# A change to a kernel

A Trainium2 kernel in raw Bass. Each change is traced through the code before it is run; then its result is given, and at the end why.

## The kernel

This version passes the check below. Parts that the changes do not touch are left out, as marked.

~~~python
from contextlib import ExitStack
import concourse.bass as bass
from concourse import mybir
F32 = mybir.dt.float32
F32R = mybir.dt.float32r
ALU = mybir.AluOpType
ACT = mybir.ActivationFunctionType
AX = mybir.AxisListType
P = 128
BANK = 512
EPS = 1e-5
HALF_ROOT = -0.5
E_BASE = 2.718281828459045
def build(nc, x, ctx_in, w_q, w_kv, w_out, gamma, beta, w_g, b_g, w_1, b_1, w_3, b_3, w_2, b_2, out):
    B, S, D = x.shape
    M = ctx_in.shape[1]
    INNER = w_q.shape[1]
    DH = 64
    H = INNER // DH
    PAIRS = H // 2
    E = w_1.shape[0]
    FF = w_1.shape[2]
    FC = FF // P
    T = B * S // P
    TB = S // P
    HM = H * M
    CH = -(-HM // P)
    N = B * S
    SCALE = DH ** -0.5
    assert D == P and TB * P == BANK and E == 8
    ctx = ExitStack()
    with ctx:
        def sb(name, shape, dt=F32):
            return ctx.enter_context(nc.sbuf_tensor(name, shape, dt))
        def sem(name):
            return ctx.enter_context(nc.semaphore(name))
        psum = ctx.enter_context(nc.psum_tensor("psum", [P, 8, BANK], F32))
        ident = sb("ident", [P, P])
# ... lines 39 to 43 left out
        wkv_sb = sb("wkv_sb", [P, 2 * INNER])
        wout_sb = sb("wout_sb", [P, PAIRS, P])
        wg_sb = sb("wg_sb", [P, E])
        bg_sb = sb("bg_sb", [P, E])
        VECS = 2 * E * FC + E + 2
        vec_rows = sb("vec_rows", [VECS, P])
        vecs = sb("vecs", [P, VECS])
        b13T = vecs[:, 0:2 * E * FC].rearrange("p (a n) -> p a n", a=2)
        b2T = vecs[:, 2 * E * FC:2 * E * FC + E]
        gamma_sb = vecs[:, VECS - 2:VECS - 1]
        beta_sb = vecs[:, VECS - 1:VECS]
        ctxT = sb("ctxT", [P, B * M])
        wqT = sb("wqT", [P, PAIRS, P])
        kT = sb("kT", [P, PAIRS, B * M])
        vT = sb("vT", [P, PAIRS, B * M])
        g_hi = sb("g_hi", [P, B, HM], F32R)
        g_lo = sb("g_lo", [P, B, HM], F32R)
        voT = sb("voT", [P, B, HM])
        vo = sb("vo", [P, B, CH, P])
# ... lines 63 to 65 left out
        xn = sb("xn", [P, T, P])
        xnT = sb("xnT", [P, T, P])
        xn_hi = sb("xn_hi", [P, T, P], F32R)
        xn_lo = sb("xn_lo", [P, T, P], F32R)
        NP_ = 4
        prob = sb("prob", [P, NP_, HM])
        probT = sb("probT", [P, 2, CH, P])
        negmax = sb("negmax", [P, T, H])
        rowsum = sb("rowsum", [P, T, H])
        x2 = sb("x2", [P, T, P])
        xf = sb("xf", [P, T, P])
        xfT = sb("xfT", [P, N])
        xf_hi = sb("xf_hi", [P, N], F32R)
        xf_lo = sb("xf_lo", [P, N], F32R)
        lg = sb("lg", [P, TB, E])
        pr = sb("pr", [P, TB, E])
# ... lines 82 to 90 left out
        comb_dram = nc.dram_tensor("comb_scratch", [E, N], F32, kind="Internal")
# ... lines 92 to 96 left out
        HB = 4
# ... lines 98 to 102 left out
        ld = {n: sem("ld_" + n) for n in ("x0", "x1", "ctx", "wq", "wk", "wv", "wout", "router", "vecs")}
# ... lines 104 to 106 left out
        pre_mm = sem("pre_mm")
        pre_act = sem("pre_act")
        pre_dve = sem("pre_dve")
        ln_stat = sem("ln_stat")
        ln_mv = sem("ln_mv")
        ln_pool = sem("ln_pool")
        ln_out = sem("ln_out")
        xn_split = sem("xn_split")
        s_mm = sem("s_mm")
        s_dve = sem("s_dve")
        s_sub = sem("s_sub")
        s_exp = sem("s_exp")
        s_rcp = sem("s_rcp")
        s_norm = sem("s_norm")
        t_used = sem("t_used")
        st_mm = sem("st_mm")
        st_free = sem("st_free")
        pv_mm = sem("pv_mm")
        x2_ok = sem("x2_ok")
        xf_hi_ok = sem("xf_hi_ok")
        xf_lo_ok = sem("xf_lo_ok")
        r_act = sem("r_act")
        r_exp1 = sem("r_exp1")
        r_dve = sem("r_dve")
        r_pr = sem("r_pr")
# ... lines 132 to 152 left out
        PER = BANK // (B * M)
        kv_groups = [range(i, min(i + PER, PAIRS)) for i in range(0, PAIRS, PER)]
        h_groups = [(par, g) for g in kv_groups for par in range(2)]
        def head_cols(a, b, par, g):
            return a[:, b, :].rearrange("p (k two m) -> p two k m", two=2, m=M)[:, par, g.start:g.stop, :]
        def bank_heads(bank, b, g):
            return bank[:, 0:len(g) * B * M].rearrange("p (h b m) -> p h b m", b=B, m=M)[:, :, b, :]
        plan = [("ctxT", 0)] + [("kT", i) for i in range(len(kv_groups))] + [("wqT", i) for i in range(PAIRS // 4)]
        plan += [("g", i) for i in range(len(h_groups))] + [("vT", i) for i in range(len(kv_groups))] + [("vecs", 0)]
        plan += [("voT", i) for i in range(len(h_groups))]
        emptied_by = {"ctxT": "a", "vecs": "a", "wqT": "a", "kT": "a", "vT": "a", "g": "ad", "voT": "a"}
        PB = 8
        def empties(n, who):
            return sum(who in emptied_by[k] for k, _ in plan[:n + 1])
        place = {key: n for n, key in enumerate(plan)}
        ROUTE_AT = {T - 3: "xfT", T - 2: "logits"}
        FIRST_ORDER = [(0, 0), (1, 0), (2, 0), (0, 1), (1, 1), (2, 1), (3, 0), (3, 1)]
        FIRST_DONE = [1 + max(j for j, (c, _) in enumerate(FIRST_ORDER) if c == k) for k in range(FC)]
        LAG_T = 3
        ORDER = [(j // 2, j % 2) for j in range(2 * FC)]
        stage = [("xnT", b) for b in range(B)]
        vo_groups = [(b, range(i, min(i + 4, CH))) for b in range(B) for i in range(0, CH, 4)]
        stage += [("vo", i) for i in range(len(vo_groups))]
        pt_groups = [range(i, min(i + 4, CH)) for i in range(0, CH, 4)]
        for t in range(T):
            stage += [("pT", t, i) for i in range(len(pt_groups))] + [("y", t)]
# ... lines 179 to 181 left out
        slot = {key: n for n, key in enumerate(stage)}
        def stage_bank(key):
            return psum[:, 6 + slot[key] % 2, :]
        def rows(c):
            return min(P, HM - c * P)
        RANKED = 2 + 2 * TB
# ... lines 188 to 202 left out
            def load_expert(e):
                for c in range(FC):
                    cols = slice(c * P, (c + 1) * P)
                    if not isinstance(e, int) or e > 0:
                        sp.wait_ge(w_split, FC * e + (c + 1 - FC))
                    sp.dma_start(w_raw[:, c, 0, :], w_1[bass.ds(e, 1), :, cols].rearrange("a k n -> (a k) n")).then_inc(raw_ok[c], 16)
                    sp.dma_start(w_raw[:, c, 1, :], w_3[bass.ds(e, 1), :, cols].rearrange("a k n -> (a k) n")).then_inc(raw_ok[c], 16)
                    sp.dma_start(w_raw[:, c, 2, :], w_2[bass.ds(e, 1), cols, :].rearrange("a k n -> (a k) n")).then_inc(raw_ok[c], 16)
# ... lines 211 to 227 left out
        def _(pool):
# ... lines 229 to 240 left out
            def rstd_step(tiles):
                n = groups[0]
                groups[0] += 1
                pool.wait_ge(ln_mv, TB * (n + 1))
                pool.tensor_scalar(rstd[:, tiles], mv[:, tiles, 1], EPS, None, ALU.add).then_inc(ln_pool, 1)
                pool.wait_ge(ln_pool, 2 * n + 1)
                pool.tensor_tensor(rstd[:, tiles], rstd[:, tiles], neg_half[:, tiles], ALU.pow).then_inc(ln_pool, 1)
            first, second = slice(0, TB), slice(TB, T)
            for tiles in (first, second, first, second):
                rstd_step(tiles)
            def lo_part(e, c):
                pool.wait_ge(hi_w, FC * e + (c + 1))
                pool.tensor_tensor(w_lo[:, c, :, :], w_raw[:, c, :, :], w_hi[:, c, :, :].bitcast(F32),
                                   ALU.subtract).then_inc(w_split, 1)
            for b in range(B):
                half = slice(b * TB, (b + 1) * TB)
                pool.wait_ge(st_free, slot[("xnT", b)] + 1)
                pool.tensor_scalar(xn_hi[:, half, :], xnT[:, half, :], 1.0, 1.0, ALU.mult, ALU.mult).then_inc(xn_split, 1)
            for c in range(FC):
                lo_part(0, c)
            def add_x(t):
                pool.wait_ge(st_free, slot[("y", t)] + 1)
                pool.tensor_tensor(x2[:, t, :], x_sb[:, t, :], xf[:, t, :], ALU.add).then_inc(x2_ok, 1)
            for t in range(T):
                pool.wait_ge(s_rcp, t + 1)
                pool.tensor_tensor(prob[:, t % NP_, :].rearrange("p (h m) -> p h m", h=H),
                                   prob[:, t % NP_, :].rearrange("p (h m) -> p h m", h=H),
                                   rowsum[:, t, :].rearrange("p (h o) -> p h o", o=1).broadcast_to([P, H, M]),
                                   ALU.mult).then_inc(s_norm, 1)
                if t >= LAG_T:
                    add_x(t - LAG_T)
            add_x(T - LAG_T)
            rstd_step(first)
            for t in range(T - LAG_T + 1, T):
                add_x(t)
                if t == T - 2:
                    pool.wait_ge(st_free, slot[("xfT", 0)] + 1)
                    pool.tensor_scalar(xf_hi[:, 0:BANK], xfT[:, 0:BANK], 1.0, 1.0, ALU.mult, ALU.mult).then_inc(xf_hi_ok, 1)
            rstd_step(second)
            pool.wait_ge(st_free, slot[("xfT", 1)] + 1)
            pool.tensor_scalar(xf_hi[:, BANK:N], xfT[:, BANK:N], 1.0, 1.0, ALU.mult, ALU.mult).then_inc(xf_hi_ok, 1)
            pool.wait_ge(r_pr, 2)
            pool.tensor_tensor(expo[1][:, :, :], euler[:, :, :], expo[1][:, :, :], ALU.pow).then_inc(r_exp1, 1)
            pool.wait_ge(acc_z, 1)
            pool.sem_inc(acc_ok, 2)
            def accumulate(e):
                for b in range(B):
                    pool.wait_ge(y_used, 2 * e + (b + 3))
                    pool.wait_ge(acc_ok, 2 * e + (b + 1))
                    pool.tensor_tensor(acc[:, b, :], acc[:, b, :], y_c[:, b, :], ALU.add).then_inc(acc_ok, 1)
# ... lines 291 to 303 left out
        def _(act):
# ... lines 305 to 307 left out
            for n, (kind, i) in enumerate(plan):
                bank = psum[:, n % PB, :]
                act.wait_ge(pre_mm, n + 1)
                if kind == "ctxT":
                    ins = act.activation(ctxT[:, :], bank[:, 0:B * M], ACT.Copy)
                elif kind == "vecs":
                    ins = act.activation(vecs[:, :], bank[:, 0:VECS], ACT.Copy)
                elif kind == "wqT":
                    ins = act.activation(wqT[:, 4 * i:4 * i + 4, :], bank.rearrange("p (a d) -> p a d", d=P), ACT.Copy)
                elif kind in ("kT", "vT"):
                    g = kv_groups[i]
                    ins = act.activation((kT if kind == "kT" else vT)[:, g.start:g.stop, :],
                                         bank[:, 0:len(g) * B * M].rearrange("p (a m) -> p a m", a=len(g)), ACT.Copy)
                else:
                    par, g = h_groups[i]
                    dst, scale = (g_hi, SCALE) if kind == "g" else (voT, 1.0)
                    for b in range(B):
                        ins = act.activation(head_cols(dst, b, par, g), bank_heads(bank, b, g), ACT.Copy, scale=scale)
                ins.then_inc(pre_act, 1)
            act.wait_ge(pre_act, len(plan))
            for b in range(B):
                act.wait_ge(st_mm, slot[("xnT", b)] + 1)
                act.activation(xnT[:, TB * b:TB * b + TB, :], stage_bank(("xnT", b)).rearrange("p (a d) -> p a d", d=P),
                               ACT.Identity, scale=gamma_sb, bias=beta_sb).then_inc(st_free, 1)
            def logits_of(b):
                return stage_bank(("logits", b))[:, 0:TB * E].rearrange("p (t e) -> p t e", e=E)
            def w_hi_part(e, c, past=None):
                act.wait_ge(raw_ok[c], 48 * e + 48)
                if past is not None:
                    act.wait_ge(g2_ok, HB + past)
                elif not isinstance(e, int) or e > 0:
                    act.wait_ge(g2_ok, HB + 2 * FC * e + (2 * c + 2 - 2 * FC))
                act.activation(w_hi[:, c, :, :], w_raw[:, c, :, :], ACT.Copy).then_inc(hi_w, 1)
            def empty_stage(key, dst, src):
                act.wait_ge(st_mm, slot[key] + 1)
                act.activation(dst, src, ACT.Copy).then_inc(st_free, 1)
            def exps(t):
                act.wait_ge(s_sub, t + 1)
                act.activation(prob[:, t % NP_, :], prob[:, t % NP_, :], ACT.Exp).then_inc(s_exp, 1)
            exps(0)
            for i, (b, g) in enumerate(vo_groups):
                act.wait_ge(st_mm, slot[("vo", i)] + 1)
                full = [c for c in g if rows(c) == P]
                src = stage_bank(("vo", i)).rearrange("p (a d) -> p a d", d=P)
                ins = act.activation(vo[:, b, full[0]:full[-1] + 1, :], src[:, 0:len(full), :], ACT.Copy)
                if len(full) < len(g):
                    c = g[-1]
                    ins = act.activation(vo[0:rows(c), b, c, :], src[0:rows(c), len(full), :], ACT.Copy)
                ins.then_inc(st_free, 1)
            exps(1)
            for c in range(FC):
                w_hi_part(0, c)
            exps(2)
            for t in range(T):
                for i, g in enumerate(pt_groups):
                    if i == len(pt_groups) - 1 and t + LAG_T < T:
                        exps(t + LAG_T)
                    act.wait_ge(st_mm, slot[("pT", t, i)] + 1)
                    if i == 0 and t >= 2:
                        act.wait_ge(st_mm, slot[("y", t - 2)] + 1)
                    full = [c for c in g if rows(c) == P]
                    src = stage_bank(("pT", t, i)).rearrange("p (a d) -> p a d", d=P)
                    ins = act.activation(probT[:, t % 2, full[0]:full[-1] + 1, :], src[:, 0:len(full), :], ACT.Copy)
                    if len(full) < len(g):
                        c = g[-1]
                        ins = act.activation(probT[0:rows(c), t % 2, c, :], src[0:rows(c), len(full), :], ACT.Copy)
                    ins.then_inc(st_free, 1)
                empty_stage(("y", t), xf[:, t, :], stage_bank(("y", t))[:, 0:P])
                if t in ROUTE_AT:
                    if ROUTE_AT[t] == "logits":
                        empty_stage(("logits", 0), lg[:, :, :], logits_of(0))
                        act.wait_ge(r_pr, 1)
                        act.activation(pr[:, :, :], pr[:, :, :], ACT.Exp).then_inc(r_act, 1)
                    else:
                        empty_stage(("xfT", 0), xfT[:, 0:BANK], stage_bank(("xfT", 0)))
            act.preload_act_table(ACT.Silu)
            def experts(e, first, last):
                if not first:
                    hi_part(2 * FC * e - 1, (2 * FC - 1) % HB)
                act.activation(b1_now[:, :], b13T[:, 0, bass.ds(FC * e, FC)], ACT.Copy).then_inc(b1_ok, 1)
                for j, (c, _) in enumerate(FIRST_ORDER if first else ORDER):
                    u = 2 * FC * e + j
                    act.wait_ge(g1a, u + 1)
                    act.wait_ge(gate_ok, u + 1)
                    if j == 0:
                        act.wait_ge(b1_ok, e + 1)
                    act.activation(silu[:, j % 2, :], psum[:, j % 2, :], ACT.Silu,
                                   bias=b1_now[:, c:c + 1]).then_inc(silu_ok, 1)
                    if j > 0:
                        hi_part(u - 1, (j - 1) % HB)
                    if first and j == 1:
                        empty_stage(("xfT", 1), xfT[:, BANK:N], stage_bank(("xfT", 1)))
                    elif first and j == 2:
                        empty_stage(("logits", 1), logit[1][:, :, :], logits_of(1))
                    elif first and j in (4, 6):
                        b = (j - 4) // 2
                        empty_stage(("combT", b), combT[:, b * BANK:(b + 1) * BANK], stage_bank(("combT", b))[0:E, :])
                    if j in (1, 3) and not first:
                        w_hi_part(e, FC // 2 + j // 2)
                    elif j in (5, 7) and not last:
                        w_hi_part(e + 1, j // 2 - FC // 2, past=(FIRST_DONE[j // 2 - FC // 2] if first else None))
            def hi_part(u, slot_h):
                act.wait_ge(gate_ok, u + 3)
                act.wait_ge(g2_ok, u + 1)
                act.activation(h_hi[:, slot_h, :], h[:, slot_h % 2, :], ACT.Copy).then_inc(hhi_ok, 1)
# ... lines 413 to 418 left out
        def _(dve):
            def copy_bank(n, kind, i):
                bank = psum[:, n % PB, :]
                dve.wait_ge(pre_mm, n + 1)
                par, g = h_groups[i]
                dve.wait_ge(pre_act, empties(n, "a"))
                for b in range(B):
                    ins = dve.scalar_tensor_tensor(
                        out=head_cols(g_lo, b, par, g), in0=bank_heads(bank, b, g), scalar=SCALE,
                        in1=head_cols(g_hi, b, par, g).bitcast(F32), op0=ALU.mult, op1=ALU.subtract)
                ins.then_inc(pre_dve, 1)
            stat, normed = [0], [0]
            def ln_stats(src, tiles):
                for t in tiles:
                    dve.bn_stats(stats[:, t, :], src[:, t, :]).then_inc(ln_stat, 1)
                    stat[0] += 1
                for k, t in enumerate(tiles):
                    dve.wait_ge(ln_stat, stat[0] - len(tiles) + k + 1)
                    dve.bn_aggr(mv[:, t, :], stats[:, t, :]).then_inc(ln_mv, 1)
            def ln_apply(n, src, dst, tiles):
                dve.wait_ge(ln_pool, 2 * n + 2)
                for t in tiles:
                    dve.tensor_scalar(dst[:, t, :], src[:, t, :], mv[:, t, 0:1], rstd[:, t:t + 1],
                                      ALU.subtract, ALU.mult).then_inc(ln_out, 1)
# ... lines 443 to 450 left out
            ln_apply(1, x_sb, xn, second)
            dve.wait_ge(ln_out, 2 * TB)
            ln_stats(xn, second)
            ln_apply(2, xn, xn, first)
            ln_apply(3, xn, xn, second)
            for n, (kind, i) in enumerate(plan):
                if kind == "g":
                    copy_bank(n, kind, i)
            for b in range(B):
                half = slice(b * TB, (b + 1) * TB)
                dve.wait_ge(xn_split, b + 1)
                dve.tensor_tensor(xn_lo[:, half, :], xnT[:, half, :], xn_hi[:, half, :].bitcast(F32),
                                  ALU.subtract).then_inc(s_dve, 1)
            def scores(t):
                return psum[:, 3 * (t % 2):3 * (t % 2) + 3, :].rearrange("p a n -> p (a n)")[:, 0:HM].rearrange("p (h m) -> p h m", h=H)
            def heads(t):
                return prob[:, t % NP_, :].rearrange("p (h m) -> p h m", h=H)
            chain = [B]
            def sums(t):
                dve.wait_ge(s_exp, t + 1)
                dve.tensor_reduce(rowsum[:, t, :], heads(t), AX.X, ALU.add).then_inc(s_dve, 1)
                chain[0] += 1
                dve.wait_ge(s_dve, chain[0])
                dve.reciprocal(rowsum[:, t, :], rowsum[:, t, :]).then_inc(s_rcp, 1)
            for t in range(T):
                dve.wait_ge(s_mm, t + 1)
                dve.tensor_reduce(negmax[:, t, :], scores(t), AX.X, ALU.max, negate=True).then_inc(s_dve, 1)
                chain[0] += 1
                dve.wait_ge(s_dve, chain[0])
                if t >= NP_:
                    dve.wait_ge(st_mm, slot[("pT", t - NP_, len(pt_groups) - 1)] + 1)
                dve.tensor_tensor(heads(t), scores(t),
                                  negmax[:, t, :].rearrange("p (h o) -> p h o", o=1).broadcast_to([P, H, M]),
                                  ALU.add).then_inc(s_sub, 1)
                if t >= 1:
                    sums(t - 1)
                if t - LAG_T - 1 >= 0:
                    dve.wait_ge(x2_ok, t - LAG_T)
                    ln_stats(x2, [t - LAG_T - 1])
            sums(T - 1)
            dve.wait_ge(ld["router"], 32)
            dve.wait_ge(const_ok, 4)
            route = [0]
            def link(ins):
                ins.then_inc(r_dve, 1)
                route[0] += 1
                dve.wait_ge(r_dve, route[0])
            def over_e(a):
                return a.rearrange("p (t o) -> p t o", o=1).broadcast_to([P, TB, E])
            def xf_lo_part(b):
                half = slice(b * BANK, (b + 1) * BANK)
                dve.wait_ge(xf_hi_ok, b + 1)
                dve.tensor_tensor(xf_lo[:, half], xfT[:, half], xf_hi[:, half].bitcast(F32), ALU.subtract).then_inc(xf_lo_ok, 1)
            def shift_logits(b):
                lgb = logit[b]
                dve.wait_ge(st_free, slot[("logits", b)] + 1)
                link(dve.tensor_tensor(lgb[:, :, :], lgb[:, :, :],
                                       bg_sb[:, :].rearrange("p (o e) -> p o e", o=1).broadcast_to([P, TB, E]), ALU.add))
                link(dve.tensor_reduce(red[:, :], lgb[:, :, :], AX.X, ALU.max))
                dve.tensor_tensor(expo[b][:, :, :], lgb[:, :, :], over_e(red[:, :]), ALU.subtract).then_inc(r_pr, 1)
            def rank_logits(b):
                lgb = logit[b]
                for t in range(TB):
                    other = lgb[:, t, :].rearrange("p (o e) -> p o e", o=1).broadcast_to([P, E, E])
                    me = lgb[:, t, :].rearrange("p (e o) -> p e o", o=1).broadcast_to([P, E, E])
                    dve.tensor_tensor(cmp_a[:, t * E:(t + 1) * E, :], other, me, ALU.is_gt).then_inc(r_dve, 1)
                    dve.tensor_tensor(cmp_b[:, t * E:(t + 1) * E, :], other, me, ALU.is_equal).then_inc(r_dve, 1)
                    route[0] += 2
                dve.wait_ge(r_dve, route[0])
                low4 = lower[:, :, :].rearrange("p e f -> p (e f)").rearrange("p (o n) -> p o n", o=1).broadcast_to([P, TB, E * E])
                b4 = cmp_b[:, :, :].rearrange("p (t e) f -> p t (e f)", t=TB)
                link(dve.tensor_tensor(b4, b4, low4, ALU.mult))
                link(dve.tensor_tensor(cmp_a[:, :, :], cmp_a[:, :, :], cmp_b[:, :, :], ALU.add))
                link(dve.tensor_reduce(rank[:, :, :].rearrange("p t e -> p (t e)"), cmp_a[:, :, :], AX.X, ALU.add))
                link(dve.tensor_scalar(rank[:, :, :], rank[:, :, :], 2.0, None, ALU.is_lt))
            def combine_weights(b):
                prb = expo[b]
                dve.wait_ge(r_exp1 if b else r_act, 1)
                link(dve.tensor_reduce(red[:, :], prb[:, :, :], AX.X, ALU.add))
                link(dve.reciprocal(red[:, :], red[:, :]))
                link(dve.tensor_tensor(prb[:, :, :], prb[:, :, :], over_e(red[:, :]), ALU.mult))
                link(dve.tensor_tensor(prb[:, :, :], prb[:, :, :], rank[:, :, :], ALU.mult))
                link(dve.tensor_reduce(red[:, :], prb[:, :, :], AX.X, ALU.add))
                link(dve.tensor_scalar(red[:, :], red[:, :], 1e-6, None, ALU.add))
                link(dve.reciprocal(red[:, :], red[:, :]))
                dve.tensor_tensor(comb[:, b * TB:(b + 1) * TB, :], prb[:, :, :], over_e(red[:, :]), ALU.mult).then_inc(comb_ok, 1)
            ln_apply(4, x2, xf, first)
            for t in range(T - LAG_T - 1, T - LAG_T + 1):
                dve.wait_ge(x2_ok, t + 1)
                ln_stats(x2, [t])
            xf_lo_part(0)
            shift_logits(0)
            rank_logits(0)
            combine_weights(0)
            for t in range(T - LAG_T + 1, T):
                dve.wait_ge(x2_ok, t + 1)
                ln_stats(x2, [t])
            dve.sem_inc(gate_ok, 2)
            dve.sem_inc(y_used, 2)
            def lo_part(u, j):
                dve.wait_ge(hhi_ok, u + 1)
                dve.tensor_tensor(h_lo[:, j % HB, :], h[:, j % 2, :], h_hi[:, j % HB, :].bitcast(F32),
                                  ALU.subtract).then_inc(hlo_ok, 1)
            def combine(e, b):
                dve.wait_ge(g2_ok, 2 * FC * e + (HB + 2 * FC - 1 + b))
                dve.wait_ge(acc_ok, 2 * e + (b + 1))
                dve.scalar_tensor_tensor(out=y_c[:, b, :], in0=psum[:, 4 + b, :], scalar=b2T[:, bass.ds(e, 1)],
                                         in1=cb[:, bass.ds(e, 1), b * BANK:(b + 1) * BANK].rearrange("p a n -> p (a n)"),
                                         op0=ALU.add, op1=ALU.mult).then_inc(y_used, 1)
            def gate(e, j, c):
                u = 2 * FC * e + j
                if not isinstance(u, int) or u >= 2:
                    dve.wait_ge(hlo_ok, u - 1)
                dve.wait_ge(g1b, u + 1)
                dve.wait_ge(silu_ok, u + 1)
                dve.scalar_tensor_tensor(out=h[:, j % 2, :], in0=psum[:, 2 + j % 2, :],
                                         scalar=b13T[:, 1, bass.ds(FC * e + c, 1)], in1=silu[:, j % 2, :],
                                         op0=ALU.add, op1=ALU.mult).then_inc(gate_ok, 1)
            def experts(e, first):
                between = {0: lambda: ln_apply(5, x2, xf, second), 1: lambda: xf_lo_part(1), 2: lambda: shift_logits(1),
                           3: lambda: rank_logits(1), 4: lambda: combine_weights(1)} if first else {}
                for j, (c, _) in enumerate(FIRST_ORDER if first else ORDER):
                    gate(e, j, c)
                    if j > 0 or not first:
                        lo_part(2 * FC * e + j - 1, (j - 1) % HB)
                    if j in between:
                        between[j]()
                    if 0 < j <= B and not first:
                        combine(e - 1, j - 1)
# ... lines 580 to 594 left out
        def _(pe):
            def mm3(dst, w_h, w_l, m_h, m_l):
                pe.matmul(dst, w_h, m_h, start=True, stop=False)
                pe.matmul(dst, w_l, m_h, start=False, stop=False)
                return pe.matmul(dst, w_h, m_l, start=False, stop=True)
            pe.wait_ge(ident_ok, 1)
            def open_pre(n):
                if n >= PB:
                    for who, s in (("a", pre_act), ("d", pre_dve)):
                        if who in emptied_by[plan[n - PB][0]]:
                            pe.wait_ge(s, empties(n - PB, who))
                return psum[:, n % PB, :]
            def both_parities(banks, g, done, left, right):
                for k, pair in enumerate(g):
                    for par in range(2):
                        r = slice(DH * par, DH * par + DH)
                        ins = pe.matmul(banks[par][:, k * B * M:(k + 1) * B * M], left[r, pair, :], right[r, pair, :],
                                        start=True, stop=True)
                        if k == len(g) - 1:
                            ins.then_inc(done, 1)
            for n, (kind, i) in enumerate(plan):
                if kind in ("g", "voT"):
                    par, g = h_groups[i]
                    if i == 0 and kind == "g":
                        pe.wait_ge(pre_act, empties(place[("wqT", PAIRS // 4 - 1)], "a"))
                    elif i == 0:
                        pe.wait_ge(ld["wout"], 16)
                        pe.wait_ge(pre_act, empties(place[("vT", len(kv_groups) - 1)], "a"))
                    if par == 0:
                        both_parities([open_pre(n), open_pre(n + 1)], g, pre_mm, *((wqT, kT) if kind == "g" else (wout_sb, vT)))
                    continue
                bank = open_pre(n)
                if kind == "ctxT":
                    pe.wait_ge(ld["ctx"], 16)
                    for b in range(B):
                        ins = pe.transpose(bank[:, b * M:(b + 1) * M], ctx_sb[:, b, :], ident[0:M, 0:M])
# ... lines 631 to 633 left out
                elif kind == "wqT":
                    if i == 0:
                        pe.wait_ge(ld["wq"], 16)
                    for k in range(4):
                        pair = 4 * i + k
                        ins = pe.transpose(bank[:, k * P:(k + 1) * P], wq_sb[:, pair * P:(pair + 1) * P], ident[:, :])
                else:
                    if i == 0:
                        pe.wait_ge(ld["wk" if kind == "kT" else "wv"], 16)
                        pe.wait_ge(pre_act, 1)
                    base = 0 if kind == "kT" else INNER
                    for k, pair in enumerate(kv_groups[i]):
                        ins = pe.matmul(bank[:, k * B * M:(k + 1) * B * M], wkv_sb[:, base + pair * P:base + (pair + 1) * P],
                                        ctxT[:, :], start=True, stop=True)
                ins.then_inc(pre_mm, 1)
            def score_mm(t):
                b = t // TB
                if t % TB == 0:
                    pe.wait_ge(s_dve, b + 1)
                if t >= 2:
                    pe.wait_ge(s_sub, t - 1)
                for k in range(3):
                    cols = slice(k * BANK, min((k + 1) * BANK, HM))
                    ins = mm3(psum[:, 3 * (t % 2) + k, 0:cols.stop - cols.start], xn_hi[:, t, :], xn_lo[:, t, :],
                              g_hi[:, b, cols], g_lo[:, b, cols])
                ins.then_inc(s_mm, 1)
            def open_stage(key):
                if slot[key] >= 2:
                    pe.wait_ge(st_free, slot[key] - 1)
                return stage_bank(key)
            pe.wait_ge(pre_act, empties(len(plan) - 1, "a"))
            pe.wait_ge(pre_dve, empties(len(plan) - 1, "d"))
            for b in range(B):
                bank = open_stage(("xnT", b))
                pe.wait_ge(ln_out, 2 * T - TB + TB * b)
                for k in range(TB):
                    ins = pe.transpose(bank[:, k * P:(k + 1) * P], xn[:, TB * b + k, :], ident[:, :])
                ins.then_inc(st_mm, 1)
            score_mm(0)
            score_mm(1)
            for i, (b, g) in enumerate(vo_groups):
                bank = open_stage(("vo", i))
                for k, c in enumerate(g):
                    ins = pe.transpose(bank[0:rows(c), k * P:(k + 1) * P], voT[:, b, c * P:c * P + rows(c)], ident[:, :])
                ins.then_inc(st_mm, 1)
            score_mm(2)
            def router_mm(kind, b):
                bank = open_stage((kind, b))
                if kind == "xfT":
                    pe.wait_ge(ln_out, 2 * T + TB * (b + 1))
                elif kind == "logits":
                    pe.wait_ge(st_free, slot[("xfT", b)] + 1)
                else:
                    pe.wait_ge(comb_ok, b + 1)
                for k in range(TB):
                    t = TB * b + k
                    if kind == "xfT":
                        ins = pe.transpose(bank[:, k * P:(k + 1) * P], xf[:, t, :], ident[:, :])
                    elif kind == "logits":
                        ins = pe.matmul(bank[:, k * E:(k + 1) * E], xfT[:, t * P:(t + 1) * P], wg_sb[:, :],
                                        start=True, stop=True)
                    else:
                        ins = pe.transpose(bank[0:E, k * P:(k + 1) * P], comb[:, t, :], ident[:, :])
                ins.then_inc(st_mm, 1)
# ... lines 698 to 717 left out
            LAG = 3
            def up(e, j, order=ORDER):
                c, b = order[j]
                u = 2 * FC * e + j
                half = slice(b * BANK, (b + 1) * BANK)
                pe.wait_ge(w_split, FC * e + (c + 1))
                pe.wait_ge(gate_ok, u + 1)
                mm3(psum[:, j % 2, :], w_hi[:, c, 0, :], w_lo[:, c, 0, :], xf_hi[:, half], xf_lo[:, half]).then_inc(g1a, 1)
                mm3(psum[:, 2 + j % 2, :], w_hi[:, c, 1, :], w_lo[:, c, 1, :], xf_hi[:, half], xf_lo[:, half]).then_inc(g1b, 1)
            def down(e, j, order=ORDER):
                c, b = order[j]
                u = 2 * FC * e + j
                pe.wait_ge(hlo_ok, u + 1)
                if c == 0:
                    pe.wait_ge(y_used, 2 * e + (b + 1))
                dst = psum[:, 4 + b, :]
                pe.matmul(dst, w_hi[:, c, 2, :], h_hi[:, j % HB, :], start=(c == 0), stop=False)
                pe.matmul(dst, w_lo[:, c, 2, :], h_hi[:, j % HB, :], start=False, stop=False)
                pe.matmul(dst, w_hi[:, c, 2, :], h_lo[:, j % HB, :], start=False, stop=(c == FC - 1)).then_inc(g2_ok, 1)
            def steady(e):
                for j in range(2 * FC):
                    k = j + LAG
                    up(e + k // (2 * FC), k % (2 * FC)) if k >= 2 * FC else up(e, k)
                    down(e, j)
# ... lines 742 to 765 left out
_INS = ['x', 'ctx_1024', 'L0_xattn_W_q', 'L0_xattn_W_kv', 'L0_xattn_W_out', 'L0_xattn_ln_gamma', 'L0_xattn_ln_beta',
        'L0_ffn_Wg', 'L0_ffn_bg', 'L0_ffn_W1', 'L0_ffn_b1', 'L0_ffn_W3', 'L0_ffn_b3', 'L0_ffn_W2', 'L0_ffn_b2']
_OUTS = [((2, 512, 128), 'float32')]
def kernel(**inputs):
# ... lines 770 to 775 left out
    for name in _INS:
        a = _np.ascontiguousarray(inputs[name])
        arrays[f"in_{name}_dram"] = a
        args.append(nc.dram_tensor(f"in_{name}_dram", a.shape, _mybir.dt.from_np(a.dtype), kind="ExternalInput").ap())
    for i, (shape, dtype) in enumerate(_OUTS):
        dt = _mybir.dt.from_np(_np.dtype(dtype))
        args.append(nc.dram_tensor(f"out_{i}_dram", shape, dt, kind="ExternalOutput").ap())
# ... lines 783 to 787 left out
~~~

## The check

Each version is built for the chip and then run in the instruction-level simulator with its race detector on. The run must end, and the outputs must be finite and agree with the reference within bounds. A version can fail by a data race, a semaphore race, a deadlock, NaN or inf, wrong values, a read of memory that it has not written, or a refusal by the build. The simulator fills memory that was never written with NaN and refuses most reads of bytes that still belong to an earlier tile.

## Change 1, to the kernel above

~~~diff
--- before.py
+++ after.py
@@ -111,17 +111,14 @@
         ln_mv = sem("ln_mv")
         ln_pool = sem("ln_pool")
         ln_out = sem("ln_out")
-        xn_split = sem("xn_split")
         s_mm = sem("s_mm")
         s_dve = sem("s_dve")
         s_sub = sem("s_sub")
         s_exp = sem("s_exp")
         s_rcp = sem("s_rcp")
         s_norm = sem("s_norm")
-        t_used = sem("t_used")
         st_mm = sem("st_mm")
         st_free = sem("st_free")
-        pv_mm = sem("pv_mm")
         x2_ok = sem("x2_ok")
         xf_hi_ok = sem("xf_hi_ok")
         xf_lo_ok = sem("xf_lo_ok")
@@ -158,20 +155,22 @@
         def bank_heads(bank, b, g):
             return bank[:, 0:len(g) * B * M].rearrange("p (h b m) -> p h b m", b=B, m=M)[:, :, b, :]
         plan = [("ctxT", 0)] + [("kT", i) for i in range(len(kv_groups))] + [("wqT", i) for i in range(PAIRS // 4)]
-        plan += [("g", i) for i in range(len(h_groups))] + [("vT", i) for i in range(len(kv_groups))] + [("vecs", 0)]
-        plan += [("voT", i) for i in range(len(h_groups))]
-        emptied_by = {"ctxT": "a", "vecs": "a", "wqT": "a", "kT": "a", "vT": "a", "g": "ad", "voT": "a"}
+        plan += [("vecs", 0)]
+        for i in range(len(h_groups)):
+            plan += [("g", i)] + ([("xnT", i // 2)] if i % 2 and i // 2 < B else [])
+        emptied_by = {"ctxT": "a", "vecs": "a", "wqT": "a", "kT": "a", "g": "ad", "xnT": "a"}
         PB = 8
         def empties(n, who):
             return sum(who in emptied_by[k] for k, _ in plan[:n + 1])
         place = {key: n for n, key in enumerate(plan)}
+        assert len(h_groups) >= 2 * B
         ROUTE_AT = {T - 3: "xfT", T - 2: "logits"}
         FIRST_ORDER = [(0, 0), (1, 0), (2, 0), (0, 1), (1, 1), (2, 1), (3, 0), (3, 1)]
         FIRST_DONE = [1 + max(j for j, (c, _) in enumerate(FIRST_ORDER) if c == k) for k in range(FC)]
         LAG_T = 3
         ORDER = [(j // 2, j % 2) for j in range(2 * FC)]
-        stage = [("xnT", b) for b in range(B)]
         vo_groups = [(b, range(i, min(i + 4, CH))) for b in range(B) for i in range(0, CH, 4)]
+        stage = [("vT", i) for i in range(len(kv_groups))] + [("voT", i) for i in range(len(h_groups))]
         stage += [("vo", i) for i in range(len(vo_groups))]
         pt_groups = [range(i, min(i + 4, CH)) for i in range(0, CH, 4)]
         for t in range(T):
@@ -252,33 +251,24 @@
                 pool.wait_ge(hi_w, FC * e + (c + 1))
                 pool.tensor_tensor(w_lo[:, c, :, :], w_raw[:, c, :, :], w_hi[:, c, :, :].bitcast(F32),
                                    ALU.subtract).then_inc(w_split, 1)
-            for b in range(B):
-                half = slice(b * TB, (b + 1) * TB)
-                pool.wait_ge(st_free, slot[("xnT", b)] + 1)
-                pool.tensor_scalar(xn_hi[:, half, :], xnT[:, half, :], 1.0, 1.0, ALU.mult, ALU.mult).then_inc(xn_split, 1)
-            for c in range(FC):
-                lo_part(0, c)
             def add_x(t):
                 pool.wait_ge(st_free, slot[("y", t)] + 1)
                 pool.tensor_tensor(x2[:, t, :], x_sb[:, t, :], xf[:, t, :], ALU.add).then_inc(x2_ok, 1)
             for t in range(T):
+                if t >= LAG_T:
+                    add_x(t - LAG_T)
+                if t - LAG_T == TB - 1:
+                    rstd_step(first)
                 pool.wait_ge(s_rcp, t + 1)
                 pool.tensor_tensor(prob[:, t % NP_, :].rearrange("p (h m) -> p h m", h=H),
                                    prob[:, t % NP_, :].rearrange("p (h m) -> p h m", h=H),
                                    rowsum[:, t, :].rearrange("p (h o) -> p h o", o=1).broadcast_to([P, H, M]),
                                    ALU.mult).then_inc(s_norm, 1)
-                if t >= LAG_T:
-                    add_x(t - LAG_T)
-            add_x(T - LAG_T)
-            rstd_step(first)
-            for t in range(T - LAG_T + 1, T):
+                if LAG_T <= t < LAG_T + FC:
+                    lo_part(0, t - LAG_T)
+            for t in range(T - LAG_T, T):
                 add_x(t)
-                if t == T - 2:
-                    pool.wait_ge(st_free, slot[("xfT", 0)] + 1)
-                    pool.tensor_scalar(xf_hi[:, 0:BANK], xfT[:, 0:BANK], 1.0, 1.0, ALU.mult, ALU.mult).then_inc(xf_hi_ok, 1)
             rstd_step(second)
-            pool.wait_ge(st_free, slot[("xfT", 1)] + 1)
-            pool.tensor_scalar(xf_hi[:, BANK:N], xfT[:, BANK:N], 1.0, 1.0, ALU.mult, ALU.mult).then_inc(xf_hi_ok, 1)
             pool.wait_ge(r_pr, 2)
             pool.tensor_tensor(expo[1][:, :, :], euler[:, :, :], expo[1][:, :, :], ALU.pow).then_inc(r_exp1, 1)
             pool.wait_ge(acc_z, 1)
@@ -314,21 +304,21 @@
                     ins = act.activation(vecs[:, :], bank[:, 0:VECS], ACT.Copy)
                 elif kind == "wqT":
                     ins = act.activation(wqT[:, 4 * i:4 * i + 4, :], bank.rearrange("p (a d) -> p a d", d=P), ACT.Copy)
-                elif kind in ("kT", "vT"):
+                elif kind == "kT":
                     g = kv_groups[i]
-                    ins = act.activation((kT if kind == "kT" else vT)[:, g.start:g.stop, :],
+                    ins = act.activation(kT[:, g.start:g.stop, :],
                                          bank[:, 0:len(g) * B * M].rearrange("p (a m) -> p a m", a=len(g)), ACT.Copy)
+                elif kind == "xnT":
+                    if i == 0:
+                        act.wait_ge(pre_act, place[("vecs", 0)] + 1)
+                    for dst in (xn_hi, xnT):
+                        ins = act.activation(dst[:, TB * i:TB * i + TB, :], bank.rearrange("p (a d) -> p a d", d=P),
+                                             ACT.Identity, scale=gamma_sb, bias=beta_sb)
                 else:
                     par, g = h_groups[i]
-                    dst, scale = (g_hi, SCALE) if kind == "g" else (voT, 1.0)
                     for b in range(B):
-                        ins = act.activation(head_cols(dst, b, par, g), bank_heads(bank, b, g), ACT.Copy, scale=scale)
+                        ins = act.activation(head_cols(g_hi, b, par, g), bank_heads(bank, b, g), ACT.Copy, scale=SCALE)
                 ins.then_inc(pre_act, 1)
-            act.wait_ge(pre_act, len(plan))
-            for b in range(B):
-                act.wait_ge(st_mm, slot[("xnT", b)] + 1)
-                act.activation(xnT[:, TB * b:TB * b + TB, :], stage_bank(("xnT", b)).rearrange("p (a d) -> p a d", d=P),
-                               ACT.Identity, scale=gamma_sb, bias=beta_sb).then_inc(st_free, 1)
             def logits_of(b):
                 return stage_bank(("logits", b))[:, 0:TB * E].rearrange("p (t e) -> p t e", e=E)
             def w_hi_part(e, c, past=None):
@@ -341,45 +331,55 @@
             def empty_stage(key, dst, src):
                 act.wait_ge(st_mm, slot[key] + 1)
                 act.activation(dst, src, ACT.Copy).then_inc(st_free, 1)
+            def empty_xfT(b):
+                half = slice(b * BANK, (b + 1) * BANK)
+                act.wait_ge(st_mm, slot[("xfT", b)] + 1)
+                act.activation(xf_hi[:, half], stage_bank(("xfT", b)), ACT.Copy).then_inc(xf_hi_ok, 1)
+                act.activation(xfT[:, half], stage_bank(("xfT", b)), ACT.Copy).then_inc(st_free, 1)
             def exps(t):
                 act.wait_ge(s_sub, t + 1)
                 act.activation(prob[:, t % NP_, :], prob[:, t % NP_, :], ACT.Exp).then_inc(s_exp, 1)
+            for i, g in enumerate(kv_groups):
+                empty_stage(("vT", i), vT[:, g.start:g.stop, :],
+                            stage_bank(("vT", i))[:, 0:len(g) * B * M].rearrange("p (a m) -> p a m", a=len(g)))
             exps(0)
+            for i, (par, g) in enumerate(h_groups):
+                act.wait_ge(st_mm, slot[("voT", i)] + 1)
+                for b in range(B):
+                    ins = act.activation(head_cols(voT, b, par, g), bank_heads(stage_bank(("voT", i)), b, g), ACT.Copy)
+                ins.then_inc(st_free, 1)
+            exps(1)
+            def empty_chunks(key, g, dst):
+                full = [c for c in g if rows(c) == P]
+                src = stage_bank(key).rearrange("p (a d) -> p a d", d=P)
+                ins = act.activation(dst[:, full[0]:full[-1] + 1, :], src[:, 0:len(full), :], ACT.Copy)
+                if len(full) < len(g):
+                    c = g[-1]
+                    ins = act.activation(dst[0:rows(c), c, :], src[0:rows(c), len(full), :], ACT.Copy)
+                ins.then_inc(st_free, 1)
             for i, (b, g) in enumerate(vo_groups):
                 act.wait_ge(st_mm, slot[("vo", i)] + 1)
-                full = [c for c in g if rows(c) == P]
-                src = stage_bank(("vo", i)).rearrange("p (a d) -> p a d", d=P)
-                ins = act.activation(vo[:, b, full[0]:full[-1] + 1, :], src[:, 0:len(full), :], ACT.Copy)
-                if len(full) < len(g):
-                    c = g[-1]
-                    ins = act.activation(vo[0:rows(c), b, c, :], src[0:rows(c), len(full), :], ACT.Copy)
-                ins.then_inc(st_free, 1)
-            exps(1)
-            for c in range(FC):
-                w_hi_part(0, c)
+                empty_chunks(("vo", i), g, vo[:, b])
             exps(2)
             for t in range(T):
                 for i, g in enumerate(pt_groups):
-                    if i == len(pt_groups) - 1 and t + LAG_T < T:
-                        exps(t + LAG_T)
                     act.wait_ge(st_mm, slot[("pT", t, i)] + 1)
                     if i == 0 and t >= 2:
                         act.wait_ge(st_mm, slot[("y", t - 2)] + 1)
-                    full = [c for c in g if rows(c) == P]
-                    src = stage_bank(("pT", t, i)).rearrange("p (a d) -> p a d", d=P)
-                    ins = act.activation(probT[:, t % 2, full[0]:full[-1] + 1, :], src[:, 0:len(full), :], ACT.Copy)
-                    if len(full) < len(g):
-                        c = g[-1]
-                        ins = act.activation(probT[0:rows(c), t % 2, c, :], src[0:rows(c), len(full), :], ACT.Copy)
-                    ins.then_inc(st_free, 1)
+                    empty_chunks(("pT", t, i), g, probT[:, t % 2])
+                if t == T - 1:
+                    act.wait_ge(r_pr, 1)
+                    act.activation(pr[:, :, :], pr[:, :, :], ACT.Exp).then_inc(r_act, 1)
                 empty_stage(("y", t), xf[:, t, :], stage_bank(("y", t))[:, 0:P])
+                if t + LAG_T < T:
+                    exps(t + LAG_T)
+                if t < FC:
+                    w_hi_part(0, t)
                 if t in ROUTE_AT:
                     if ROUTE_AT[t] == "logits":
                         empty_stage(("logits", 0), lg[:, :, :], logits_of(0))
-                        act.wait_ge(r_pr, 1)
-                        act.activation(pr[:, :, :], pr[:, :, :], ACT.Exp).then_inc(r_act, 1)
                     else:
-                        empty_stage(("xfT", 0), xfT[:, 0:BANK], stage_bank(("xfT", 0)))
+                        empty_xfT(0)
             act.preload_act_table(ACT.Silu)
             def experts(e, first, last):
                 if not first:
@@ -396,7 +396,7 @@
                     if j > 0:
                         hi_part(u - 1, (j - 1) % HB)
                     if first and j == 1:
-                        empty_stage(("xfT", 1), xfT[:, BANK:N], stage_bank(("xfT", 1)))
+                        empty_xfT(1)
                     elif first and j == 2:
                         empty_stage(("logits", 1), logit[1][:, :, :], logits_of(1))
                     elif first and j in (4, 6):
@@ -456,11 +456,11 @@
             for n, (kind, i) in enumerate(plan):
                 if kind == "g":
                     copy_bank(n, kind, i)
-            for b in range(B):
-                half = slice(b * TB, (b + 1) * TB)
-                dve.wait_ge(xn_split, b + 1)
-                dve.tensor_tensor(xn_lo[:, half, :], xnT[:, half, :], xn_hi[:, half, :].bitcast(F32),
-                                  ALU.subtract).then_inc(s_dve, 1)
+                elif kind == "xnT":
+                    half = slice(i * TB, (i + 1) * TB)
+                    dve.wait_ge(pre_act, empties(n, "a"))
+                    dve.tensor_tensor(xn_lo[:, half, :], xnT[:, half, :], xn_hi[:, half, :].bitcast(F32),
+                                      ALU.subtract).then_inc(s_dve, 1)
             def scores(t):
                 return psum[:, 3 * (t % 2):3 * (t % 2) + 3, :].rearrange("p a n -> p (a n)")[:, 0:HM].rearrange("p (h m) -> p h m", h=H)
             def heads(t):
@@ -482,11 +482,12 @@
                 dve.tensor_tensor(heads(t), scores(t),
                                   negmax[:, t, :].rearrange("p (h o) -> p h o", o=1).broadcast_to([P, H, M]),
                                   ALU.add).then_inc(s_sub, 1)
-                if t >= 1:
-                    sums(t - 1)
                 if t - LAG_T - 1 >= 0:
                     dve.wait_ge(x2_ok, t - LAG_T)
                     ln_stats(x2, [t - LAG_T - 1])
+                if t >= 1:
+                    sums(t - 1)
+            ln_apply(4, x2, xf, first)
             sums(T - 1)
             dve.wait_ge(ld["router"], 32)
             dve.wait_ge(const_ok, 4)
@@ -500,6 +501,7 @@
             def xf_lo_part(b):
                 half = slice(b * BANK, (b + 1) * BANK)
                 dve.wait_ge(xf_hi_ok, b + 1)
+                dve.wait_ge(st_free, slot[("xfT", b)] + 1)
                 dve.tensor_tensor(xf_lo[:, half], xfT[:, half], xf_hi[:, half].bitcast(F32), ALU.subtract).then_inc(xf_lo_ok, 1)
             def shift_logits(b):
                 lgb = logit[b]
@@ -534,17 +536,17 @@
                 link(dve.tensor_scalar(red[:, :], red[:, :], 1e-6, None, ALU.add))
                 link(dve.reciprocal(red[:, :], red[:, :]))
                 dve.tensor_tensor(comb[:, b * TB:(b + 1) * TB, :], prb[:, :, :], over_e(red[:, :]), ALU.mult).then_inc(comb_ok, 1)
-            ln_apply(4, x2, xf, first)
-            for t in range(T - LAG_T - 1, T - LAG_T + 1):
+            def late_stats(t):
                 dve.wait_ge(x2_ok, t + 1)
                 ln_stats(x2, [t])
+            late_stats(T - 4)
             xf_lo_part(0)
+            late_stats(T - 3)
             shift_logits(0)
             rank_logits(0)
+            late_stats(T - 2)
             combine_weights(0)
-            for t in range(T - LAG_T + 1, T):
-                dve.wait_ge(x2_ok, t + 1)
-                ln_stats(x2, [t])
+            late_stats(T - 1)
             dve.sem_inc(gate_ok, 2)
             dve.sem_inc(y_used, 2)
             def lo_part(u, j):
@@ -613,15 +615,12 @@
                         if k == len(g) - 1:
                             ins.then_inc(done, 1)
             for n, (kind, i) in enumerate(plan):
-                if kind in ("g", "voT"):
+                if kind == "g":
                     par, g = h_groups[i]
-                    if i == 0 and kind == "g":
+                    if i == 0:
                         pe.wait_ge(pre_act, empties(place[("wqT", PAIRS // 4 - 1)], "a"))
-                    elif i == 0:
-                        pe.wait_ge(ld["wout"], 16)
-                        pe.wait_ge(pre_act, empties(place[("vT", len(kv_groups) - 1)], "a"))
                     if par == 0:
-                        both_parities([open_pre(n), open_pre(n + 1)], g, pre_mm, *((wqT, kT) if kind == "g" else (wout_sb, vT)))
+                        both_parities([open_pre(n), open_pre(n + 1)], g, pre_mm, wqT, kT)
                     continue
                 bank = open_pre(n)
                 if kind == "ctxT":
@@ -637,13 +636,16 @@
                     for k in range(4):
                         pair = 4 * i + k
                         ins = pe.transpose(bank[:, k * P:(k + 1) * P], wq_sb[:, pair * P:(pair + 1) * P], ident[:, :])
+                elif kind == "xnT":
+                    pe.wait_ge(ln_out, 2 * T - TB + TB * i)
+                    for k in range(TB):
+                        ins = pe.transpose(bank[:, k * P:(k + 1) * P], xn[:, TB * i + k, :], ident[:, :])
                 else:
                     if i == 0:
-                        pe.wait_ge(ld["wk" if kind == "kT" else "wv"], 16)
+                        pe.wait_ge(ld["wk"], 16)
                         pe.wait_ge(pre_act, 1)
-                    base = 0 if kind == "kT" else INNER
                     for k, pair in enumerate(kv_groups[i]):
-                        ins = pe.matmul(bank[:, k * B * M:(k + 1) * B * M], wkv_sb[:, base + pair * P:base + (pair + 1) * P],
+                        ins = pe.matmul(bank[:, k * B * M:(k + 1) * B * M], wkv_sb[:, pair * P:(pair + 1) * P],
                                         ctxT[:, :], start=True, stop=True)
                 ins.then_inc(pre_mm, 1)
             def score_mm(t):
@@ -663,20 +665,28 @@
                 return stage_bank(key)
             pe.wait_ge(pre_act, empties(len(plan) - 1, "a"))
             pe.wait_ge(pre_dve, empties(len(plan) - 1, "d"))
-            for b in range(B):
-                bank = open_stage(("xnT", b))
-                pe.wait_ge(ln_out, 2 * T - TB + TB * b)
-                for k in range(TB):
-                    ins = pe.transpose(bank[:, k * P:(k + 1) * P], xn[:, TB * b + k, :], ident[:, :])
-                ins.then_inc(st_mm, 1)
             score_mm(0)
             score_mm(1)
+            pe.wait_ge(ld["wv"], 16)
+            for i, g in enumerate(kv_groups):
+                bank = open_stage(("vT", i))
+                for k, pair in enumerate(g):
+                    ins = pe.matmul(bank[:, k * B * M:(k + 1) * B * M],
+                                    wkv_sb[:, INNER + pair * P:INNER + (pair + 1) * P], ctxT[:, :], start=True, stop=True)
+                ins.then_inc(st_mm, 1)
+            pe.wait_ge(ld["wout"], 16)
+            for i, (par, g) in enumerate(h_groups):
+                if par == 0:
+                    pe.wait_ge(st_free, slot[("vT", i // 2)] + 1)
+                    both_parities([open_stage(("voT", i)), open_stage(("voT", i + 1))], g, st_mm, wout_sb, vT)
+            score_mm(2)
             for i, (b, g) in enumerate(vo_groups):
+                if i == 0:
+                    pe.wait_ge(st_free, slot[("voT", len(h_groups) - 1)] + 1)
                 bank = open_stage(("vo", i))
                 for k, c in enumerate(g):
                     ins = pe.transpose(bank[0:rows(c), k * P:(k + 1) * P], voT[:, b, c * P:c * P + rows(c)], ident[:, :])
                 ins.then_inc(st_mm, 1)
-            score_mm(2)
             def router_mm(kind, b):
                 bank = open_stage((kind, b))
                 if kind == "xfT":
~~~

### Trace

1. Hunks in order.
- Semaphores `xn_split`, `t_used`, `pv_mm` are dropped.
- `plan` loses vT and voT, gains `xnT`, and moves `vecs` earlier. `stage` loses xnT and gains vT and voT.
- Pool: the xn_hi and xf_hi writes go; `lo_part(0, c)`, `add_x` and `rstd_step(first)` move.
- ACT plan: an xnT branch writes `xn_hi` and `xnT`.
- ACT later: `empty_xfT`, vT/voT emptying and `empty_chunks` are new; `exps(t + LAG_T)`, `w_hi_part(0, t)` and the router Exp move.
- DVE: xn_lo moves into the plan loop, ln_stats goes before sums, `ln_apply(4)` moves earlier, `late_stats` is new.
- PE: xnT is in the plan; vT and voT are in the stage; `score_mm(2)` goes before vo.

2. Sizes. B=2, S=512, T=8, TB=4. M is not printed. Three score banks mean 1024 < HM <= 1536; M=77, H=16 serves as a worked case: PAIRS=8, PER=3, 3 kv_groups, 6 h_groups, CH=10, 3 pt_groups, 6 vo_groups. `assert len(h_groups) >= 2 * B` gives 6 >= 4.

3. Plan by hand: ctxT 0, kT 1-3, wqT 4-5, vecs 6, g0 7, g1 8, xnT0 9, g2 10, g3 11, xnT1 12, g4 13, g5 14. Is each pair that `both_parities([open_pre(n), open_pre(n + 1)]...)` needs adjacent? 7/8, 10/11 and 13/14 are, since xnT follows only odd i. The incs of `pre_mm` come par 0 then par 1, and the Trainium skill's TensorE page says matmuls complete in program order, so ACT's `pre_mm >= n + 1` names the right bank.

4. Bank reuse in the plan: n=8..14 reuse banks of n=0..6, all "a" kinds, and `open_pre` waits `pre_act >= n - 7`. No g bank is reused inside the plan. Afterwards PE waits pre_act 15 and pre_dve 6; DVE makes 6 incs, one per `copy_bank`. Scores (banks 0-5) and stage (6-7) start on empty banks.

5. ACT xnT: are gamma and beta written first? `vecs` is plan 6, and `act.wait_ge(pre_act, place[("vecs", 0)] + 1)` waits for 7 before xnT0. The PE transpose waits `ln_out` 12 for i=0 and 16 for i=1; DVE's four `ln_apply` calls give 4, 8, 12, 16, all ahead of its plan loop, and the one wait inside each is for Pool's `ln_pool`. Both activations read PSUM and write 4-byte elements to SBUF, which ACT may do. The increment rides on the second one; the skill calls ScalarE a strict FIFO, so it covers the first. PE reads xn_hi after pre_act 15.

6. DVE xn_lo: it waits `empties(n, "a")`, 10 and 13, then reads xnT and xn_hi. The two `s_dve` incs precede the chain, which still starts at `[B]`. `score_mm(0)` waits 1 and `score_mm(4)` waits 2. Counts agree.

7. Stage slots: vT 0-2, voT 3-8, vo 9-14, then pT and y. PE vT2 waits st_free 1. For voT i=0, PE waits st_free 1, then `open_stage` asks 2 and 3: slot 3 takes bank 7 (slot 1 freed) and slot 4 takes bank 6 (slot 2 freed). For i=2: 2, then 4 and 5. For i=4: 3, then 6 and 7. Each vT group is therefore written before it is read. Vo waits st_free 9, so all voT is written. ACT empties vT, voT, vo in that order, one inc each.

8. Start-up cycle? ACT: vT, exps(0), voT, exps(1), vo, exps(2). PE: scores 0 and 1, vT, voT, score 2, vo. exps(0) and exps(1) need only subs 0 and 1, and sums(0) follows exps(0). score_mm(2) needs s_sub 1. exps(2) needs score 2, issued before vo. No cycle.

9. Main loop. PE's loop (lines 698-717) and the stage tail (179-181) are left out; ACT's order fixes the stage order. Is there a cycle from moving stats ahead of sums? DVE t=4 waits x2_ok 1 before sums(3). Pool t=3 now runs add_x(0) before its wait on s_rcp 4, and add_x(0) needs only y(0). y(0) needs norm(0), from sums(0) at DVE t=1. ACT issues exps(3) after y(0). At a general t, DVE needs add_x(t-4), which Pool runs before norm(t-1), the consumer of sums(t-1). This closes.

10. Pool t=6: add_x(3), then `rstd_step(first)` with n=4 waits ln_mv 20. The twentieth inc is tile 3's stats at DVE t=7, before sums(6), and norm(6) awaits sums(6). With the old DVE order stats would also come, so long as sums(6) needs no norm(6); it needs exps(6), issued after y(3). add_x(3) precedes the rstd step. DVE t=7 needs score 7, whose wait is s_sub 6, not any later norm. No circle.

11. `lo_part(0, t - LAG_T)` at Pool t=3..6 waits hi_w 1..4; ACT produces these at t=0..3 after y(t) and exps(t+3), whose predecessors are earlier Pool iterations. All four w_split incs still come, in c order.

12. Tail. `ln_apply(4)` waits ln_pool 10, from the n=4 step. It overwrites xf tiles 0-3: their readers add_x(0..3) finished, as DVE waited x2_ok 4. ACT's empty_xfT(0) at t=5 needs the transpose after ln_out 20, which now precedes sums(7). norm(7) follows sums(7), and pT(7) follows norm(7).

13. At ACT t=7, `act.wait_ge(r_pr, 1)` stands before y(7). Does shift_logits(0) need y(7)? DVE before it needs x2_ok 5 and 6 (y(4), y(5)), xfT0 and logits0, all emptied by ACT t=6. add_x(5) follows norm(7), which precedes pT(7). late_stats(6) needs y(6); late_stats(7), which needs y(7), stands last, after combine_weights(0), which needs the Exp ACT issues before y(7). This holds.

14. `empty_xfT`: xf_hi_ok on the first activation, st_free on the second. `xf_lo_part` waits on both, so xfT is complete when subtracted. Two xf_hi_ok incs arrive as before, and the logits matmul waits st_free for xfT. The second half at experts j=1 feeds DVE `between[1]`; its transpose waits ln_apply(5), `between[0]`, fed by rstd n=5 after all add_x.

15. Dropped waits: `act.wait_ge(pre_act, len(plan))` protected vecs for ACT; the wait for 7 now does. DVE's b13T and b2T reads follow pre_act 15. No printed line uses the dropped semaphores. `vo[:, b]` and `probT[:, t % 2]` leave trailing dimensions whole, then are indexed as [P, CH, P], with the same bytes as before.

16. Weighing: every count and order traced closes. The riskiest new access is PE's read of voT and vT through recycled stage banks, closed by `pe.wait_ge(st_free, slot[("voT", len(h_groups) - 1)] + 1)` and the per-group vT wait. The remaining doubt is the unprinted PE loop under the new ACT and Pool order. The forecast is a pass.

Verdict before the run: it passes the check (chance of passing: 86 in 100).

### Result

The version passed the check.

## Why change 1 passed

A near version deadlocked:

~~~text
DeadlockException: Deadlock detected!
simulate(): machine quiescent with 24 timeline(s) still parked — deadlock:
  core 0 I-1570: parked on SemWait { wait: SyncWait { sync_type: semaphore, id: 124, ant_name: Some("s_norm"), wait_mode: sem_ge_imm, wait_value: Some(4), wait_reg: None }, receive_overhead_ns: 12 }
  core 0 I-217: parked on SemWait { wait: SyncWait { sync_type: semaphore, id: 142, ant_name: Some("hi_w"), wait_mode: sem_ge_imm, wait_value: Some(3), wait_reg: None }, receive_overhead_ns: 35 }
[cut]
~~~

From that version to this one:

~~~diff
--- before.py
+++ after.py
@@ -265,6 +265,6 @@
                                    rowsum[:, t, :].rearrange("p (h o) -> p h o", o=1).broadcast_to([P, H, M]),
                                    ALU.mult).then_inc(s_norm, 1)
-                if t < FC:
-                    lo_part(0, t)
+                if LAG_T <= t < LAG_T + FC:
+                    lo_part(0, t - LAG_T)
             for t in range(T - LAG_T, T):
                 add_x(t)
~~~

It holds because Pool's split of expert 0's weights trails the ACT cast that feeds it: `if LAG_T <= t < LAG_T + FC:` with `lo_part(0, t - LAG_T)`. ACT issues `w_hi_part(0, t)` only after `exps(t + LAG_T)`. For the third part that is `exps(5)`, which waits for `s_sub` 6. DVE reaches that subtraction only after its pass t=4, where `dve.wait_ge(x2_ok, t - LAG_T)` asks for `x2_ok` 1. `add_x(0)` supplies it, in Pool pass 3. Pool now waits for `hi_w` 3 in pass 5, after `add_x(0)`.

The near version ran `lo_part(0, t)` under `if t < FC`, so Pool waited for `hi_w` 3 in pass 2, ahead of `add_x(0)`. That is a ring: Pool on ACT, ACT on DVE, DVE on Pool. The message prints `hi_w` with `wait_value: Some(3)`, and `s_norm` at 4, likely PE waiting for the normalization of pass 3 that Pool never reached. The earlier waits were met: `exps(4)` needs `s_sub` 5, issued before DVE's `x2_ok` wait. In the kernel before the change, `w_hi_part(0, c)` and `lo_part(0, c)` stood ahead of both loops. The deciding rule is in the code, in-order queues with these waits; the message confirms it.

On a chip. No chip run of this version is shown, and a pass in the simulator leaves that open.

The trace in hindsight. The forecast was right. Step 11 decided it: it pairs `hi_w` 1..4 at Pool passes 3..6 with ACT passes 0..3 and says the predecessors lie in earlier Pool passes. Recounted for the third part, `x2_ok` 1 comes in pass 3 and the wait in pass 5. Step 9 supplies the `add_x` side. Step 11 is brief and does not name the ring through `x2_ok`, and step 16 ranks the voT banks as riskiest. Step 2 guesses M=77, H=16, so the slot and plan numbers in steps 3 to 7 rest on that guess. Steps 9, 10 and 12 lean on PE's left-out loop; the result settles that it ends under the simulator's schedule.

To carry over. When work with a cross-engine wait is moved into a software-pipelined loop, follow that wait through the producer's own queue and check that nothing it needs is issued later on the waiting engine, here `add_x(0)`.
